# Gated relational graph convolution, then masked graph attention with layer normalisation

A Trainium2 kernel in raw Bass, and a series of changes to it. Each change is traced through the code, then its result is given.

Sixty-four graphs run as 16 groups of four, and each step of `steps` works on five consecutive groups, `a` the newest to `e` the oldest. The sync engine loads inputs into rings indexed by `slot` (four entries) and stores results from `out_sb`, which like most working buffers is indexed by `half` (two entries). The tensor engine does the products and transposes into eight PSUM banks, the scalar engine the tanh, exp and PSUM copies, the vector engine the masks, maxima and statistics, and GpSimd the small normalisation terms and the output. Each stage has a semaphore that rises by one per group, and a reader or re-user waits for a group's `done` count on it or on a semaphore raised later. A second pass with the other relations' messages runs only if `adj` holds a value above 1.

## The inputs

The reference program's inputs, by name, type and shape:

~~~text
x: float32 [64, 128, 128]
adj: int32 [64, 128, 128]
nodemask: float32 [64, 128]
L0_gnn_W_fwd: float32 [128, 128]
L0_gnn_W_bwd: float32 [128, 128]
L0_gnn_W_loop: float32 [128, 128]
L0_gnn_Wg_fwd: float32 [128, 128]
L0_gnn_Wg_bwd: float32 [128, 128]
L0_gnn_Wg_loop: float32 [128, 128]
L0_gnn_b_fwd: float32 [39, 128]
L0_gnn_b_bwd: float32 [39, 128]
L0_gnn_b_loop: float32 [1, 128]
L0_gnn_bg_fwd: float32 [39, 128]
L0_gnn_bg_bwd: float32 [39, 128]
L0_gnn_bg_loop: float32 [1, 128]
L1_gnn_W: float32 [128, 128]
L1_gnn_a: float32 [256]
~~~

## The kernel

This version passes the check below.

~~~python
import concourse.bass as bass
from concourse import mybir
from contextlib import ExitStack
F32 = mybir.dt.float32
BF16 = mybir.dt.bfloat16
I32 = mybir.dt.int32
ALU = mybir.AluOpType
ACT = mybir.ActivationFunctionType
X_AXIS = mybir.AxisListType.X
B, N, D = 64, 128, 128
G = 4
GROUPS = B // G
RING = 4
AGES = 5
RELATIONS = 39
EPS = 1e-5
SLOPE = 0.2
MASKED = -2.0 ** 126
FLOOR = -1e30
WARM_PRODUCTS = (7, 3)
PARTS = 3
TERMS = PARTS * G * 2
class Group:
    def __init__(self, quad, offset, live=True):
        self.quad, self.offset, self.live = quad, offset, live
        self.slot = offset % RING
        self.half = offset % 2
        self.done = RING * quad + offset + 1
        self.loads = 16 * (quad + offset // RING + 1)
        self.stores = 16 * (2 * quad + offset // 2 + 2)
    def back(self, n):
        return Group(self.quad, self.offset - n)
def steps(engine, quad0, body, after_first=None):
    def step(quad, j, k):
        groups = []
        for age in range(AGES):
            live = k is None or 0 <= k - age < GROUPS
            groups.append(Group(quad, j - age, live))
        body(*groups)
    for k in range(RING):
        step(quad0, k, k)
        if k == 0 and after_first:
            after_first()
    with engine.Fori(quad0 + 1, quad0 + GROUPS // RING) as quad:
        for j in range(RING):
            step(quad, j, None)
    for j in range(AGES - 1):
        step(quad0 + GROUPS // RING, j, GROUPS + j)
def wait_reuse(engine, semaphore, count):
    if not isinstance(count, int) or count > 0:
        engine.wait_ge(semaphore, count)
def gnn_kernel(nc, x_both, adj, loop_weights, loop_biases, w_dir, wT_dir, wgT_dir, rel_bias, att_weights,
               selectors, out):
    extra_dram = nc.dram_tensor("relation_messages", [N, B, D], F32, kind="Internal").ap()
    ctx = ExitStack()
    with ctx:
        def sb(name, shape, dt=F32):
            return ctx.enter_context(nc.sbuf_tensor(name, shape, dt))
        def sem(name):
            return ctx.enter_context(nc.semaphore(name))
        x_sb = sb("x_sb", [128, RING, 2, G, 128])
        adj_sb = sb("adj_sb", [N, RING, G, N], I32)
        extra_sb = sb("extra_sb", [N, RING, G, D])
        gate_sb = sb("gate_sb", [N, 2, G, D])
        vals_sb = sb("vals_sb", [N, 2, G, D])
        one_sb = sb("one_sb", [N, 2, G, N])
        zero_sb = sb("zero_sb", [N, RING, G, N], BF16)
        sum_sb = sb("sum_sb", [N, 2, G, D])
        y_sb = sb("y_sb", [N, RING, G, D])
        stats1 = sb("stats1", [N, 2, G, 6])
        mv1 = sb("mv1", [N, 2, G, 2])
        norm1 = sb("norm1", [N, RING, 2, G])
        yT_sb = sb("yT_sb", [D, 2, G, N])
        wh_sb = sb("wh_sb", [N, RING, G, D + 2])
        parts_sb = sb("parts_sb", [N, 2, PARTS, G, 2], BF16)
        rest_sb = sb("rest_sb", [N, 2, G, 2])
        rows_sb = sb("rows_sb", [TERMS, 2, N], BF16)
        slope_sb = sb("slope_sb", [N, 2, G, N])
        logit_sb = sb("logit_sb", [N, 2, G, N])
        rowmax = sb("rowmax", [N, 2, G])
        negmax = sb("negmax", [N, 2, G])
        e_sb = sb("e_sb", [N, 2, G, N])
        rowsum = sb("rowsum", [N, 2, G])
        safesum = sb("safesum", [N, 2, G])
        y_scale = sb("y_scale", [N, 2, G])
        eT_sb = sb("eT_sb", [N, 2, G, N])
        z_sb = sb("z_sb", [N, 2, G, D])
        stats2 = sb("stats2", [N, 2, G, 6])
        mv2 = sb("mv2", [N, 2, G, 2])
        norm2 = sb("norm2", [N, 2, 5, G])
        out_sb = sb("out_sb", [N, 2, G, D])
        adj_over = sb("adj_over", [N, 2, G, N])
        adj_sum = sb("adj_sum", [N, 2])
        adj_total = sb("adj_total", [N, 1])
        adj_high = sb("adj_high", [N, 1])
        flag_sb = sb("flag_sb", [1, 1], I32)
        ident_bf = sb("ident_bf", [128, 128], BF16)
        masked_ident = sb("masked_ident", [128, 128], BF16)
        sel_f = sb("sel_f", [TERMS, 2, G, N])
        sel = sb("sel", [TERMS, 2, G, N], BF16)
        ones_f = sb("ones_f", [128, 1])
        ones_bf = sb("ones_bf", [128, 128], BF16)
        zeros_f = sb("zeros_f", [128, 128])
        zero_cols = sb("zero_cols", [N, G, 2])
        neg_one = sb("neg_one", [N, 1])
        act_warm = sb("act_warm", [N, 1])
        neg_half = sb("neg_half", [N, G])
        eps_sb = sb("eps_sb", [N, G])
        loop_in = sb("loop_in", [D, 3 * D])
        whg = sb("whg", [D, 2 * D])
        att_in = sb("att_in", [D, 4 * D + 4])
        w1u = sb("w1u", [D, D + 2])
        wdir_sb = sb("wdir_sb", [D, 2, D])
        wgTdir_sb = sb("wgTdir_sb", [D, 2, D])
        whg_dir = sb("whg_dir", [D, 2, 2 * D])
        bias_in = sb("bias_in", [128, 2 * D])
        bias_rest = sb("bias_rest", [128, 2 * D])
        bias_part = sb("bias_part", [128, PARTS, 2 * D], BF16)
        bias_bf = sb("bias_bf", [128, 2 * D], BF16)
        rel_adj = sb("rel_adj", [N, N], I32)
        rel_xT = sb("rel_xT", [D, N])
        rel_adjf = sb("rel_adjf", [N, N])
        rel_adjT = sb("rel_adjT", [N, N])
        rel_hg = sb("rel_hg", [N, 2, 2 * D])
        rel_rows = sb("rel_rows", [N, 2, 2 * D])
        rel_pre = sb("rel_pre", [N, 2, 2 * D])
        rel_gate = sb("rel_gate", [N, 2, D])
        rel_mask = sb("rel_mask", [N, 2, N])
        rel_vals = sb("rel_vals", [N, 2, D])
        rel_id = sb("rel_id", [N, 1])
        rel_out = sb("rel_out", [N, D])
        w_sb, wgT_sb, wT_sb = (loop_in[:, i * D:(i + 1) * D] for i in range(3))
        ident, centre_sb, watt_sb = (att_in[:, i * D:(i + 1) * D] for i in range(3))
        a_sb = att_in[:, 3 * D:3 * D + 2]
        w1u_raw = att_in[:, 3 * D + 2:4 * D + 4]
        def bank(name, free=(512,), dt=F32):
            return ctx.enter_context(nc.psum_tensor(name, [128, *free], dt))
        ps_t0 = bank("ps_t0", (G, 128))
        ps_t1 = bank("ps_t1", (G, 128))
        ps_hg = [bank(f"ps_hg{i}", (2, 256)) for i in range(2)]
        ps_o = bank("ps_o", (G, 128))
        ps_w0 = bank("ps_w0")
        ps_w1 = bank("ps_w1")
        ps_m = bank("ps_m", (G, 128))
        wh_ps = [t[:, 0:2 * (D + 2)].rearrange("p (b d) -> p b d", b=2) for t in (ps_w0, ps_w1)]
        rows_ps = ps_w0[0:TERMS, 384:448].bitcast(BF16)
        logit_ps = ps_w1[:, :].rearrange("p (b d) -> p b d", b=G)
        s_x = [sem(f"x_in{i}") for i in range(RING)]
        s_adj = [sem(f"adj_in{i}") for i in range(RING)]
        s_extra = [sem(f"extra_in{i}") for i in range(RING)]
        s_stored = [sem(f"stored{i}") for i in range(2)]
        s_w0, s_w1 = sem("loop_weights_in"), sem("loop_biases_in")
        s_w2, s_w3 = sem("attention_weights_in"), sem("selectors_in")
        names = ("hg_ready0 hg_ready1 gate_ready0 gate_ready1 vals0_ready vals_ready one_ready zero_ready over_ready total_ready "
                 "o_ready sum_ready y_ready stats1_ready mv1_ready var1_ready rstd1_ready "
                 "yT_ready yT_copied wh_ready0 wh_ready1 wh_copied hi_ready rest_ready mid_ready parts_ready "
                 "rows_ready rows_copied logit_ready slope_ready lrelu_ready rowmax_ready negmax_ready e_ready eT_ready "
                 "eT_copied m_ready safesum_ready y_scale_ready square_ready eps_ready z_ready stats2_ready mv2_ready negmean2_ready var2_ready "
                 "rstd2_ready out_ready")
        s = {name: sem(name) for name in names.split()}
        s_const = sem("constants_ready")
        s_setup_pe = sem("setup_products")
        s_setup_dve = sem("setup_copies")
        s_flag = sem("flag_steps")
        s_dir_in, s_dir_pe, s_dir_dve = sem("dir_weights_in"), sem("dir_products"), sem("dir_copies")
        s_rel_in, s_rel_rows, s_rel_store = sem("rel_in"), sem("rel_rows_in"), sem("rel_stored")
        s_rel_pe, s_rel_dve, s_rel_act = sem("rel_products"), sem("rel_vector"), sem("rel_gates")
        REL_PE = RELATIONS + 5
        REL_DVE = 4 * RELATIONS + 4
        LOOP_COPIES = 8
        block = ctx.enter_context(nc.Block())
        @block.sync
        def _(sp):
            QUADS = GROUPS // RING
            def load(g, first):
                wait_reuse(sp, s["vals_ready"], g.back(RING).done)
                wait_reuse(sp, s["y_ready"], g.back(RING).done)
                wait_reuse(sp, s["zero_ready"], g.back(RING).done)
                wait_reuse(sp, s["one_ready"], g.back(RING).done)
                wait_reuse(sp, s["over_ready"], g.back(RING).done)
                at = RING * (g.quad - first) + g.offset
                sp.dma_start(x_sb[:, g.slot].rearrange("p t b n -> p (t b n)"), x_both[:, bass.ds(at, 1), :])\
                    .then_inc(s_x[g.slot], 16)
                sp.dma_start(adj_sb[:, g.slot], adj[:, bass.ds(at * G, G), :]).then_inc(s_adj[g.slot], 16)
                if first:
                    sp.dma_start(extra_sb[:, g.slot], extra_dram[:, bass.ds(at * G, G), :])\
                        .then_inc(s_extra[g.slot], 16)
            def store(g, first):
                at = RING * (g.quad - first) + g.offset
                sp.wait_ge(s["out_ready"], g.done)
                sp.dma_start(out[:, bass.ds(at * G, G), :], out_sb[:, g.half]).then_inc(s_stored[g.half], 16)
            def run(first):
                load(Group(first, 0), first)
                load(Group(first, 1), first)
                for j in range(RING):
                    load(Group(first, j + 2), first)
                with sp.Fori(first + 1, first + QUADS - 1) as quad:
                    for j in range(RING):
                        load(Group(quad, j + 2), first)
                        store(Group(quad, j - RING), first)
                last = first + QUADS - 1
                for j in range(RING):
                    if j < 2:
                        load(Group(last, j + 2), first)
                    store(Group(last, j - RING), first)
                for j in range(RING):
                    store(Group(last, j), first)
                end = Group(last, RING - 1)
                for g in (end.back(1), end):
                    sp.wait_ge(s_stored[g.half], g.stores)
            for half in s_stored:
                sp.sem_inc(half, 16)
            sp.dma_start(loop_in[:, :], loop_weights).then_inc(s_w0, 16)
            run(0)
            sp.wait_ge(s_flag, 4)
            some = sp.value_load(flag_sb[0:1, 0:1], min_val=0, max_val=N)
            with sp.If(some > 0):
                sp.dma_start(wdir_sb[:, :, :], w_dir).then_inc(s_dir_in, 16)
                sp.dma_start(wgTdir_sb[:, :, :], wgT_dir).then_inc(s_dir_in, 16)
                sp.dma_start(whg_dir[:, :, 0:D], wT_dir).then_inc(s_dir_in, 16)
                with sp.Fori(0, B) as b:
                    group, graph = b // G, b % G
                    wait_reuse(sp, s_rel_store, 16 * b)
                    sp.dma_start(rel_xT[:, :], x_both[:, bass.ds(group, 1), bass.ds(graph * N + G * D, N)])\
                        .then_inc(s_rel_in, 16)
                    sp.dma_start(rel_adj[:, :], adj[:, bass.ds(b, 1), :]).then_inc(s_rel_in, 16)
                    with sp.Fori(0, RELATIONS) as r:
                        sp.wait_ge(s_rel_act, RELATIONS * b + r)
                        sp.wait_ge(s_rel_pe, REL_PE * b + r + 4)
                        sp.dma_start(rel_rows[:, :, :].rearrange("p a d -> p (a d)"),
                                     rel_bias[bass.ds(r, 1), :].broadcast_to([128, 4 * D]))\
                            .then_inc(s_rel_rows, 16)
                    sp.wait_ge(s_rel_dve, REL_DVE * (b + 1))
                    sp.dma_start(extra_dram[:, bass.ds(b, 1), :], rel_out[:, :]).then_inc(s_rel_store, 16)
                sp.wait_ge(s_rel_store, 16 * B)
                run(QUADS)
        @block.tensor
        def _(pe):
            def warm(products):
                for _ in range(products):
                    nc.tensor.matmul(ps_m[:, :, :], ones_bf[:, :], ones_bf[:, :].unsqueeze(1).broadcast_to([128, G, 128]),
                                     start=True, stop=True)
            pe.wait_ge(s_const, 4)
            warm(WARM_PRODUCTS[0])
            pe.wait_ge(s_w0, 16)
            nc.tensor.matmul(ps_o[:, 0, :], w_sb, wgT_sb, start=True, stop=True).then_inc(s_setup_pe, 1)
            warm(WARM_PRODUCTS[1])
            pe.wait_ge(s_w2, 16)
            nc.tensor.matmul(ps_m[:, 0, 0:2], watt_sb, a_sb, start=True, stop=True).then_inc(s_setup_pe, 1)
            pe.wait_ge(s_setup_dve, LOOP_COPIES)
            def attention_weights():
                pe.wait_ge(s_setup_dve, LOOP_COPIES + 2)
                nc.tensor.matmul(ps_m[:, 1:3, :].rearrange("p a b -> p (a b)")[:, 0:D + 2], centre_sb, w1u_raw,
                                 start=True, stop=True).then_inc(s_setup_pe, 1)
            both_biases = bias_bf[0:96, :].unsqueeze(1).broadcast_to([96, 2, 2 * D])
            def h_g(a, p):
                nc.tensor.matmul(ps_hg[p][:, :, :], ones_bf[0:96, :], both_biases, start=True, stop=False)
                for i in range(2):
                    last = nc.tensor.matmul(ps_hg[p][:, i, :], x_sb[:, a.slot, 1, 2 * p + i, :], whg[:, :],
                                            start=False, stop=(i == 1))
                last.then_inc(s[f"hg_ready{p}"], 1)
            def body(a, b, c, d, e):
                if a.live:
                    pe.wait_ge(s_x[a.slot], a.loads)
                    wait_reuse(pe, s["vals0_ready"], b.done)
                    h_g(a, 0)
                if b.live:
                    pe.wait_ge(s["one_ready"], b.done)
                    pe.wait_ge(s["vals_ready"], b.done)
                    wait_reuse(pe, s["y_ready"], c.done)
                    for i in range(G):
                        last = nc.tensor.matmul(ps_o[:, i, :], one_sb[:, b.half, i, :], vals_sb[:, b.half, i, :],
                                                start=True, stop=True)
                    last.then_inc(s["o_ready"], 1)
                if a.live and not d.live:
                    h_g(a, 1)
                if c.live:
                    pe.wait_ge(s["parts_ready"], c.done)
                    pe.wait_ge(s["wh_copied"], c.done)
                    nc.tensor.transpose(rows_ps, parts_sb[:, c.half].rearrange("n p b t -> n (p b t)"),
                                        ident_bf[:, :]).then_inc(s["rows_ready"], 1)
                if d.live:
                    pe.wait_ge(s["e_ready"], d.done)
                    wait_reuse(pe, s["eT_copied"], e.done)
                    for i in range(G):
                        last = nc.tensor.transpose(ps_t1[:, i, :], e_sb[:, d.half, i, :], ident)
                    last.then_inc(s["eT_ready"], 1)
                if c.live:
                    pe.wait_ge(s["zero_ready"], c.done)
                    pe.wait_ge(s["rows_copied"], c.done)
                    nc.tensor.matmul(logit_ps, masked_ident[:, :], zero_sb[:, c.slot], start=True, stop=False)
                    nc.tensor.matmul(logit_ps, rows_sb[:, c.half, :], sel[:, 0], start=False, stop=False)
                    for i in range(G):
                        last = nc.tensor.matmul(logit_ps[:, i, :], sel[:, 1, i, :], rows_sb[:, c.half, :],
                                                start=False, stop=(i == G - 1))
                    last.then_inc(s["logit_ready"], 1)
                if b.live:
                    pe.wait_ge(s["y_ready"], b.done)
                    wait_reuse(pe, s["yT_copied"], c.done)
                    for i in range(G):
                        last = nc.tensor.transpose(ps_t0[:, i, :], y_sb[:, b.slot, i, :], ident)
                    last.then_inc(s["yT_ready"], 1)
                if d.live:
                    pe.wait_ge(s["eT_copied"], d.done)
                    wait_reuse(pe, s["z_ready"], e.done)
                    for i in range(G):
                        last = nc.tensor.matmul(ps_m[:, i, :], eT_sb[:, d.half, i, :], wh_sb[:, d.slot, i, 0:D],
                                                start=True, stop=True)
                    last.then_inc(s["m_ready"], 1)
                if b.live:
                    pe.wait_ge(s["yT_copied"], b.done)
                    wait_reuse(pe, s["rows_copied"], c.done)
                    for p in range(2):
                        if p == 1:
                            wait_reuse(pe, s["lrelu_ready"], c.done)
                        for i in range(2):
                            last = nc.tensor.matmul(wh_ps[p][:, i, :], yT_sb[:, b.half, 2 * p + i, :], w1u[:, :],
                                                    start=True, stop=True)
                        last.then_inc(s[f"wh_ready{p}"], 1)
                if a.live and d.live:
                    h_g(a, 1)
            steps(pe, 0, body, attention_weights)
            pe.wait_ge(s_flag, 2)
            pe.wait_ge(s["yT_copied"], GROUPS)
            nc.tensor.matmul(ps_t0[0:1, 0, 0:1], adj_high[:, :], ones_f[:, :], start=True, stop=True)\
                .then_inc(s_flag, 1)
            pe.wait_ge(s_flag, 4)
            some = pe.value_load(flag_sb[0:1, 0:1], min_val=0, max_val=N)
            with pe.If(some > 0):
                pe.wait_ge(s_dir_in, 48)
                for i in range(2):
                    last = nc.tensor.matmul(ps_o[:, i, :], wdir_sb[:, i, :], wgTdir_sb[:, i, :], start=True, stop=True)
                last.then_inc(s_dir_pe, 1)
                pe.wait_ge(s_dir_dve, 1)
                with pe.Fori(0, B) as b:
                    pe.wait_ge(s_rel_in, 32 * b + 32)
                    pe.wait_ge(s_rel_dve, REL_DVE * b + 1)
                    nc.tensor.transpose(ps_t1[:, 0, :], rel_adjf[:, :], ident).then_inc(s_rel_pe, 1)
                    for i in range(2):
                        nc.tensor.matmul(ps_hg[i][:, 0, :], rel_xT[:, :], whg_dir[:, i, :], start=True, stop=True)\
                            .then_inc(s_rel_pe, 1)
                    nc.tensor.matmul(ps_o[:, 0, :], zeros_f[:, :], zeros_f[:, :], start=True, stop=False)\
                        .then_inc(s_rel_pe, 1)
                    with pe.Fori(0, RELATIONS) as r:
                        pe.wait_ge(s_rel_dve, REL_DVE * b + 4 * r + 7)
                        nc.tensor.matmul(ps_o[:, 0, :], rel_mask[:, 0, :], rel_vals[:, 0, :], start=False, stop=False)
                        nc.tensor.matmul(ps_o[:, 0, :], rel_mask[:, 1, :], rel_vals[:, 1, :], start=False, stop=False)\
                            .then_inc(s_rel_pe, 1)
                    nc.tensor.matmul(ps_o[:, 0, :], zeros_f[:, :], zeros_f[:, :], start=False, stop=True)\
                        .then_inc(s_rel_pe, 1)
                    pe.wait_ge(s_rel_dve, REL_DVE * (b + 1))
                steps(pe, GROUPS // RING, body)
        @block.scalar
        def _(act):
            act.dma_start(bias_in[:, :], loop_biases.broadcast_to([128, 2 * D])).then_inc(s_w1, 16)
            act.dma_start(att_in[:, 0:4 * D + 2], att_weights).then_inc(s_w2, 16)
            act.dma_start(sel_f[:, :, :, :], selectors.rearrange("r (c b n) -> r c b n", c=2, b=G)).then_inc(s_w3, 16)
            act.wait_ge(s_const, 4)
            nc.scalar.activation(act_warm[:, :], neg_one[:, :], ACT.Tanh, scale=0.5)
            def gates(a, p):
                act.wait_ge(s[f"hg_ready{p}"], a.done)
                nc.scalar.activation(gate_sb[:, a.half, 2 * p:2 * p + 2, :], ps_hg[p][:, :, D:2 * D],
                                     ACT.Tanh, scale=0.5).then_inc(s[f"gate_ready{p}"], 1)
            def body(a, b, c, d, e):
                if d.live:
                    act.wait_ge(s["negmax_ready"], d.done)
                    for i in range(G):
                        last = nc.scalar.activation(e_sb[:, d.half, i, :], logit_sb[:, d.half, i, :], ACT.Exp,
                                                    bias=negmax[:, d.half, i:i + 1],
                                                    accum_out=rowsum[:, d.half, i:i + 1])
                    last.then_inc(s["e_ready"], 1)
                if c.live:
                    act.wait_ge(s["rows_ready"], c.done)
                    wait_reuse(act, s["logit_ready"], e.done)
                    nc.scalar.copy(rows_sb[:, c.half, :], rows_ps).then_inc(s["rows_copied"], 1)
                if a.live:
                    wait_reuse(act, s["vals_ready"], c.done)
                    gates(a, 0)
                if d.live:
                    act.wait_ge(s["eT_ready"], d.done)
                    nc.scalar.copy(eT_sb[:, d.half], ps_t1[:, :, :]).then_inc(s["eT_copied"], 1)
                if c.live:
                    act.wait_ge(s["logit_ready"], c.done)
                    wait_reuse(act, s["lrelu_ready"], e.done)
                    nc.scalar.mul(slope_sb[:, c.half], logit_ps, SLOPE).then_inc(s["slope_ready"], 1)
                if b.live:
                    act.wait_ge(s["yT_ready"], b.done)
                    wait_reuse(act, s["wh_ready1"], b.back(2).done)
                    nc.scalar.copy(yT_sb[:, b.half], ps_t0[:, :, :]).then_inc(s["yT_copied"], 1)
                if a.live:
                    if not d.live:
                        gates(a, 1)
                    act.wait_ge(s_adj[a.slot], a.loads)
                    wait_reuse(act, s["total_ready"], c.done)
                    nc.scalar.activation(adj_over[:, a.half], adj_sb[:, a.slot], ACT.Relu, bias=neg_one[:, :],
                                         accum_out=adj_sum[:, a.half:a.half + 1]).then_inc(s["over_ready"], 1)
                if b.live:
                    act.wait_ge(s["rstd1_ready"], b.done)
                    for i in range(G):
                        if i % 2 == 0:
                            act.wait_ge(s[f"wh_ready{i // 2}"], b.done)
                        last = nc.scalar.mul(wh_sb[:, b.slot, i, :], wh_ps[i // 2][:, i % 2, :],
                                             norm1[:, b.slot, 1, i:i + 1])
                    last.then_inc(s["wh_copied"], 1)
                if a.live and d.live:
                    gates(a, 1)
            steps(act, 0, body)
            act.wait_ge(s_flag, 4)
            some = act.value_load(flag_sb[0:1, 0:1], min_val=0, max_val=N)
            with act.If(some > 0):
                with act.Fori(0, B) as b:
                    with act.Fori(0, RELATIONS) as r:
                        act.wait_ge(s_rel_dve, REL_DVE * b + 4 * r + 5)
                        nc.scalar.activation(rel_gate[:, :, :], rel_pre[:, :, D:2 * D], ACT.Tanh, scale=0.5)\
                            .then_inc(s_rel_act, 1)
                steps(act, GROUPS // RING, body)
        @block.vector
        def _(dve):
            nc.vector.memset(bias_bf[:, :], 0.0).then_inc(s_const, 1)
            nc.vector.memset(ones_bf[:, :], 1.0).then_inc(s_const, 1)
            nc.vector.memset(neg_one[:, :], -1.0).then_inc(s_const, 1)
            dve.wait_ge(s_w1, 16)
            nc.vector.tensor_scalar(bias_in[:, 0:D], bias_in[:, 0:D], 0.5, None, ALU.mult).then_inc(s_setup_dve, 1)
            dve.wait_ge(s_setup_dve, 1)
            nc.vector.tensor_copy(bias_part[:, 0, :], bias_in[:, :]).then_inc(s_setup_dve, 1)
            dve.wait_ge(s_setup_dve, 2)
            nc.vector.tensor_tensor(bias_rest[:, :], bias_in[:, :], bias_part[:, 0, :], ALU.subtract)\
                .then_inc(s_setup_dve, 1)
            dve.wait_ge(s_setup_dve, 3)
            nc.vector.tensor_copy(bias_part[:, 1, :], bias_rest[:, :]).then_inc(s_setup_dve, 1)
            dve.wait_ge(s_setup_dve, 4)
            nc.vector.tensor_tensor(bias_part[:, 2, :], bias_rest[:, :], bias_part[:, 1, :], ALU.subtract)\
                .then_inc(s_setup_dve, 1)
            dve.wait_ge(s_setup_dve, 5)
            dve.wait_ge(s_const, 4)
            for part in range(PARTS):
                row = 32 * part
                last = nc.vector.tensor_copy(bias_bf[row:row + 1, :], bias_part[row:row + 1, part, :])
            last.then_inc(s_setup_dve, 1)
            dve.wait_ge(s_w0, 16)
            nc.vector.tensor_scalar(whg[:, 0:D], wT_sb, 0.5, None, ALU.mult).then_inc(s_setup_dve, 1)
            dve.wait_ge(s_setup_pe, 1)
            nc.vector.tensor_copy(whg[:, D:2 * D], ps_o[:, 0, :]).then_inc(s_setup_dve, 1)
            dve.wait_ge(s_w2, 16)
            nc.vector.tensor_copy(ident_bf[:, :], ident)
            nc.vector.tensor_scalar(masked_ident[:, :], ident, MASKED, None, ALU.mult)
            dve.wait_ge(s_w3, 16)
            nc.vector.tensor_copy(sel[:, :, :, :], sel_f[:, :, :, :]).then_inc(s_setup_dve, 1)
            dve.wait_ge(s_setup_pe, 2)
            nc.vector.tensor_copy(w1u_raw[:, D:D + 2], ps_m[:, 0, 0:2]).then_inc(s_setup_dve, 1)
            def attention_weights():
                dve.wait_ge(s_setup_pe, 3)
                nc.vector.tensor_copy(w1u[:, :], ps_m[:, 1:3, :].rearrange("p a b -> p (a b)")[:, 0:D + 2])\
                    .then_inc(s_setup_dve, 1)
            def values(a, p):
                dve.wait_ge(s[f"gate_ready{p}"], a.done)
                return nc.vector.scalar_tensor_tensor(
                    vals_sb[:, a.half, 2 * p:2 * p + 2, :], gate_sb[:, a.half, 2 * p:2 * p + 2, :], 1.0,
                    ps_hg[p][:, :, 0:D], ALU.add, ALU.mult)
            def body(a, b, c, d, e, extra=False):
                if a.live:
                    dve.wait_ge(s_adj[a.slot], a.loads)
                    wait_reuse(dve, s["o_ready"], c.done)
                    nc.vector.tensor_scalar(one_sb[:, a.half], adj_sb[:, a.slot], 1, None, ALU.is_equal)\
                        .then_inc(s["one_ready"], 1)
                    wait_reuse(dve, s["logit_ready"], a.back(RING).done)
                    nc.vector.tensor_scalar(zero_sb[:, a.slot], adj_sb[:, a.slot], 0, None, ALU.is_equal)\
                        .then_inc(s["zero_ready"], 1)
                if e.live:
                    dve.wait_ge(s_const, 4)
                    dve.wait_ge(s["stats2_ready"], e.done)
                    for i in range(G):
                        last = nc.vector.bn_aggr(mv2[:, e.half, i, :], stats2[:, e.half, i, :])
                    last.then_inc(s["mv2_ready"], 1)
                if b.live:
                    dve.wait_ge(s["o_ready"], b.done)
                    messages = ps_o[:, :, :]
                    if extra:
                        dve.wait_ge(s_extra[b.slot], b.loads - 16 * (GROUPS // RING))
                        nc.vector.tensor_tensor(sum_sb[:, b.half], ps_o[:, :, :], extra_sb[:, b.slot], ALU.add)\
                            .then_inc(s["sum_ready"], 1)
                        dve.wait_ge(s["sum_ready"], b.done - GROUPS)
                        messages = sum_sb[:, b.half]
                    nc.vector.scalar_tensor_tensor(y_sb[:, b.slot], messages, 0.0, x_sb[:, b.slot, 0], ALU.max, ALU.add)\
                        .then_inc(s["y_ready"], 1)
                if b.live:
                    dve.wait_ge(s["y_ready"], b.done)
                    for i in range(G):
                        last = nc.vector.bn_stats(stats1[:, b.half, i, :], y_sb[:, b.slot, i, :])
                    last.then_inc(s["stats1_ready"], 1)
                if a.live:
                    values(a, 0).then_inc(s["vals0_ready"], 1)
                if b.live:
                    dve.wait_ge(s_const, 4)
                    dve.wait_ge(s["stats1_ready"], b.done)
                    for i in range(G):
                        last = nc.vector.bn_aggr(mv1[:, b.half, i, :], stats1[:, b.half, i, :])
                    last.then_inc(s["mv1_ready"], 1)
                if c.live:
                    dve.wait_ge(s["slope_ready"], c.done)
                    wait_reuse(dve, s["e_ready"], e.done)
                    nc.vector.tensor_tensor(logit_sb[:, c.half], logit_ps, slope_sb[:, c.half], ALU.max)\
                        .then_inc(s["lrelu_ready"], 1)
                if d.live:
                    dve.wait_ge(s["e_ready"], d.done)
                    if not c.live:
                        dve.wait_ge(s["square_ready"], d.back(2).done)
                    nc.vector.tensor_scalar(safesum[:, d.half, :], rowsum[:, d.half, :], 0.5, None, ALU.max)\
                        .then_inc(s["safesum_ready"], 1)
                if c.live:
                    dve.wait_ge(s["lrelu_ready"], c.done)
                    nc.vector.tensor_reduce(rowmax[:, c.half, :], logit_sb[:, c.half], X_AXIS, ALU.max)\
                        .then_inc(s["rowmax_ready"], 1)
                if d.live:
                    dve.wait_ge(s["safesum_ready"], d.done)
                    dve.wait_ge(s["rstd1_ready"], d.done)
                    nc.vector.tensor_tensor(y_scale[:, d.half, :], safesum[:, d.half, :], norm1[:, d.slot, 1, :], ALU.mult)\
                        .then_inc(s["y_scale_ready"], 1)
                if c.live:
                    dve.wait_ge(s["rowmax_ready"], c.done)
                    nc.vector.tensor_scalar(negmax[:, c.half, :], rowmax[:, c.half, :], FLOOR, -1.0,
                                            ALU.max, ALU.mult).then_inc(s["negmax_ready"], 1)
                if d.live:
                    dve.wait_ge(s["y_scale_ready"], d.done)
                    dve.wait_ge(s["m_ready"], d.done)
                    if not c.live:
                        dve.wait_ge(s["out_ready"], d.back(2).done)
                    for i in range(G):
                        last = nc.vector.scalar_tensor_tensor(z_sb[:, d.half, i, :], y_sb[:, d.slot, i, :],
                                                              y_scale[:, d.half, i:i + 1], ps_m[:, i, :],
                                                              ALU.mult, ALU.add)
                    last.then_inc(s["z_ready"], 1)
                if a.live:
                    values(a, 1).then_inc(s["vals_ready"], 1)
                if d.live:
                    dve.wait_ge(s["z_ready"], d.done)
                    for i in range(G):
                        last = nc.vector.bn_stats(stats2[:, d.half, i, :], z_sb[:, d.half, i, :])
                    last.then_inc(s["stats2_ready"], 1)
            steps(dve, 0, body, attention_weights)
            dve.wait_ge(s["total_ready"], GROUPS)
            nc.vector.memset(ones_f[:, :], 1.0).then_inc(s_flag, 1)
            nc.vector.tensor_scalar(adj_high[:, :], adj_total[:, :], 0.0, None, ALU.is_gt).then_inc(s_flag, 1)
            dve.wait_ge(s_flag, 3)
            nc.vector.tensor_copy(flag_sb[:, :], ps_t0[0:1, 0, 0:1]).then_inc(s_flag, 1)
            dve.wait_ge(s_flag, 4)
            some = dve.value_load(flag_sb[0:1, 0:1], min_val=0, max_val=N)
            with dve.If(some > 0):
                nc.vector.memset(zeros_f[:, :], 0.0)
                dve.wait_ge(s_dir_pe, 1)
                nc.vector.tensor_copy(whg_dir[:, :, D:2 * D], ps_o[:, 0:2, :]).then_inc(s_dir_dve, 1)
                with dve.Fori(0, B) as b:
                    dve.wait_ge(s_rel_in, 32 * b + 32)
                    nc.vector.tensor_copy(rel_adjf[:, :], rel_adj[:, :]).then_inc(s_rel_dve, 1)
                    dve.wait_ge(s_rel_pe, REL_PE * b + 3)
                    nc.vector.tensor_copy(rel_adjT[:, :], ps_t1[:, 0, :])
                    nc.vector.tensor_copy(rel_hg[:, 0, :], ps_hg[0][:, 0, :])
                    nc.vector.tensor_copy(rel_hg[:, 1, :], ps_hg[1][:, 0, :]).then_inc(s_rel_dve, 1)
                    nc.vector.memset(rel_id[:, :], 1.0).then_inc(s_rel_dve, 1)
                    with dve.Fori(0, RELATIONS) as r:
                        dve.wait_ge(s_rel_dve, REL_DVE * b + 4 * r + 3)
                        nc.vector.tensor_scalar(rel_id[:, :], rel_id[:, :], 1.0, None, ALU.add).then_inc(s_rel_dve, 1)
                        dve.wait_ge(s_rel_rows, 16 * (RELATIONS * b + r) + 16)
                        nc.vector.tensor_tensor(rel_pre[:, :, :], rel_hg[:, :, :], rel_rows[:, :, :], ALU.add)\
                            .then_inc(s_rel_dve, 1)
                        dve.wait_ge(s_rel_dve, REL_DVE * b + 4 * r + 5)
                        dve.wait_ge(s_rel_pe, REL_PE * b + r + 4)
                        nc.vector.tensor_scalar(rel_mask[:, 0, :], rel_adjT[:, :], rel_id[:, :], 0.5,
                                                ALU.is_equal, ALU.mult)
                        nc.vector.tensor_scalar(rel_mask[:, 1, :], rel_adjf[:, :], rel_id[:, :], 0.5,
                                                ALU.is_equal, ALU.mult).then_inc(s_rel_dve, 1)
                        dve.wait_ge(s_rel_act, RELATIONS * b + r + 1)
                        nc.vector.scalar_tensor_tensor(rel_vals[:, :, :], rel_gate[:, :, :], 1.0,
                                                       rel_pre[:, :, 0:D], ALU.add, ALU.mult).then_inc(s_rel_dve, 1)
                    dve.wait_ge(s_rel_pe, REL_PE * (b + 1))
                    wait_reuse(dve, s_rel_store, 16 * b)
                    nc.vector.tensor_copy(rel_out[:, :], ps_o[:, 0, :]).then_inc(s_rel_dve, 1)
                def body_extra(a, b, c, d, e):
                    body(a, b, c, d, e, extra=True)
                steps(dve, GROUPS // RING, body_extra)
        @block.gpsimd
        def _(pool):
            nc.gpsimd.memset(neg_half[:, :], -0.5)
            nc.gpsimd.memset(zero_cols[:, :, :], 0.0)
            nc.gpsimd.memset(adj_total[:, :], 0.0)
            nc.gpsimd.memset(eps_sb[:, :], EPS).then_inc(s_const, 1)
            pool.wait_ge(s_const, 4)
            def body(a, b, c, d, e):
                if c.live:
                    e_cols = wh_sb[:, c.slot, :, D:D + 2]
                    pool.wait_ge(s["wh_copied"], c.done)
                    wait_reuse(pool, s["rows_ready"], e.done)
                    nc.gpsimd.tensor_tensor(parts_sb[:, c.half, 0], e_cols, zero_cols[:, :, :], ALU.add)\
                        .then_inc(s["hi_ready"], 1)
                    pool.wait_ge(s["hi_ready"], c.done)
                    nc.gpsimd.tensor_tensor(rest_sb[:, c.half], e_cols, parts_sb[:, c.half, 0], ALU.subtract)\
                        .then_inc(s["rest_ready"], 1)
                    pool.wait_ge(s["rest_ready"], c.done)
                    nc.gpsimd.tensor_tensor(parts_sb[:, c.half, 1], rest_sb[:, c.half], zero_cols[:, :, :], ALU.add)\
                        .then_inc(s["mid_ready"], 1)
                    pool.wait_ge(s["mid_ready"], c.done)
                    nc.gpsimd.tensor_tensor(parts_sb[:, c.half, 2], rest_sb[:, c.half], parts_sb[:, c.half, 1],
                                            ALU.subtract).then_inc(s["parts_ready"], 1)
                if e.live:
                    pool.wait_ge(s_stored[e.half], e.back(2).stores)
                    pool.wait_ge(s["safesum_ready"], e.done)
                    nc.gpsimd.tensor_tensor(norm2[:, e.half, 0, :], safesum[:, e.half, :], safesum[:, e.half, :], ALU.mult)\
                        .then_inc(s["square_ready"], 1)
                    pool.wait_ge(s["square_ready"], e.done)
                    nc.gpsimd.tensor_tensor(norm2[:, e.half, 1, :], norm2[:, e.half, 0, :], eps_sb[:, :], ALU.mult)\
                        .then_inc(s["eps_ready"], 1)
                    pool.wait_ge(s["eps_ready"], e.done)
                    pool.wait_ge(s["mv2_ready"], e.done)
                    nc.gpsimd.tensor_tensor(norm2[:, e.half, 3, :], mv2[:, e.half, :, 1], norm2[:, e.half, 1, :], ALU.add)\
                        .then_inc(s["var2_ready"], 1)
                    nc.gpsimd.tensor_scalar(norm2[:, e.half, 2, :], mv2[:, e.half, :, 0], -1.0, 1.0, ALU.mult, ALU.mult)\
                        .then_inc(s["negmean2_ready"], 1)
                    pool.wait_ge(s["var2_ready"], e.done)
                    nc.gpsimd.tensor_tensor(norm2[:, e.half, 4, :], norm2[:, e.half, 3, :], neg_half[:, :], ALU.pow)\
                        .then_inc(s["rstd2_ready"], 1)
                if b.live:
                    pool.wait_ge(s["mv1_ready"], b.done)
                    nc.gpsimd.tensor_tensor(norm1[:, b.slot, 0, :], mv1[:, b.half, :, 1], eps_sb[:, :], ALU.add)\
                        .then_inc(s["var1_ready"], 1)
                    pool.wait_ge(s["var1_ready"], b.done)
                    nc.gpsimd.tensor_tensor(norm1[:, b.slot, 1, :], norm1[:, b.slot, 0, :], neg_half[:, :], ALU.pow)\
                        .then_inc(s["rstd1_ready"], 1)
                if a.live:
                    pool.wait_ge(s["over_ready"], a.done)
                    wait_reuse(pool, s["total_ready"], b.done)
                    nc.gpsimd.tensor_tensor(adj_total[:, :], adj_total[:, :], adj_sum[:, a.half:a.half + 1], ALU.add)\
                        .then_inc(s["total_ready"], 1)
                if e.live:
                    pool.wait_ge(s_const, 4)
                    pool.wait_ge(s["rstd2_ready"], e.done)
                    pool.wait_ge(s["negmean2_ready"], e.done)
                    for i in range(G):
                        last = nc.gpsimd.tensor_scalar(out_sb[:, e.half, i, :], z_sb[:, e.half, i, :],
                                                       norm2[:, e.half, 2, i:i + 1], norm2[:, e.half, 4, i:i + 1],
                                                       ALU.add, ALU.mult)
                    last.then_inc(s["out_ready"], 1)
            steps(pool, 0, body)
            pool.wait_ge(s_flag, 4)
            some = pool.value_load(flag_sb[0:1, 0:1], min_val=0, max_val=N)
            with pool.If(some > 0):
                steps(pool, GROUPS // RING, body)
def kernel(x, adj, nodemask, L0_gnn_W_fwd, L0_gnn_W_bwd, L0_gnn_W_loop, L0_gnn_Wg_fwd, L0_gnn_Wg_bwd,
           L0_gnn_Wg_loop, L0_gnn_b_fwd, L0_gnn_b_bwd, L0_gnn_b_loop, L0_gnn_bg_fwd, L0_gnn_bg_bwd,
           L0_gnn_bg_loop, L1_gnn_W, L1_gnn_a):
    import numpy as np
    import concourse.bacc as bacc
    from concourse.bass_utils import run_bass_kernel_spmd
    selectors = np.zeros((PARTS, G, 2, 2, G, N), np.float32)
    for b in range(G):
        for which in range(2):
            selectors[:, b, which, which, b, :] = 1.0
    grouped = np.asarray(x).reshape(GROUPS, G, N, D)
    x_both = np.stack([grouped.transpose(2, 0, 1, 3), grouped.transpose(3, 0, 1, 2)], axis=2)
    identity = np.eye(D, dtype=np.float32)
    def beside(*parts):
        return np.concatenate([np.asarray(t) for t in parts], axis=1)
    def stacked(fwd, bwd):
        return np.stack([np.asarray(fwd), np.asarray(bwd)], axis=1)
    arrays = {
        "x_both": x_both.reshape(128, GROUPS, 2 * G * 128), "adj": np.asarray(adj).transpose(1, 0, 2),
        "loop_weights": beside(L0_gnn_W_loop, np.asarray(L0_gnn_Wg_loop).T, np.asarray(L0_gnn_W_loop).T),
        "loop_biases": beside(L0_gnn_b_loop, L0_gnn_bg_loop),
        "w_dir": stacked(L0_gnn_W_fwd, L0_gnn_W_bwd),
        "wT_dir": stacked(np.asarray(L0_gnn_W_fwd).T, np.asarray(L0_gnn_W_bwd).T),
        "wgT_dir": stacked(np.asarray(L0_gnn_Wg_fwd).T, np.asarray(L0_gnn_Wg_bwd).T),
        "rel_bias": beside(L0_gnn_b_fwd, L0_gnn_bg_fwd, L0_gnn_b_bwd, L0_gnn_bg_bwd),
        "att_weights": beside(identity, identity - np.float32(1.0 / D), L1_gnn_W, np.asarray(L1_gnn_a).reshape(2, D).T,
                              np.asarray(L1_gnn_W).T),
        "selectors": selectors.reshape(TERMS, 2 * G * N),
    }
    arrays = {name: np.ascontiguousarray(a) for name, a in arrays.items()}
    nc = bacc.Bacc("TRN2", target_bir_lowering=False, num_devices=1)
    ins = [nc.dram_tensor(name, a.shape, mybir.dt.from_np(a.dtype), kind="ExternalInput").ap()
           for name, a in arrays.items()]
    out = nc.dram_tensor("out", (N, B, D), F32, kind="ExternalOutput").ap()
    gnn_kernel(nc, *ins, out)
    r = run_bass_kernel_spmd(nc, [arrays], core_ids=[0])
    return np.ascontiguousarray(r.results[0]["out"].transpose(1, 0, 2))
~~~

## The check

Each version is built for the chip and then run in the instruction-level simulator with its race detector on. The run must end, and the outputs must be finite and agree with the reference within bounds. A version can fail by a data race (a PSUM bank conflict among them), a semaphore race, a deadlock, NaN or inf, wrong values, a read of memory that it has not written, or a refusal by the build. The simulator fills memory that was never written with NaN and refuses most reads of bytes that still belong to an earlier tile.

## Change 1, to the kernel above

~~~diff
--- before.py
+++ after.py
@@ -252,6 +252,7 @@
                 pe.wait_ge(s_setup_dve, LOOP_COPIES + 2)
                 nc.tensor.matmul(ps_m[:, 1:3, :].rearrange("p a b -> p (a b)")[:, 0:D + 2], centre_sb, w1u_raw,
                                  start=True, stop=True).then_inc(s_setup_pe, 1)
+                pe.wait_ge(s_setup_dve, LOOP_COPIES + 3)
             both_biases = bias_bf[0:96, :].unsqueeze(1).broadcast_to([96, 2, 2 * D])
             def h_g(a, p):
                 nc.tensor.matmul(ps_hg[p][:, :, :], ones_bf[0:96, :], both_biases, start=True, stop=False)
@@ -272,8 +273,6 @@
                         last = nc.tensor.matmul(ps_o[:, i, :], one_sb[:, b.half, i, :], vals_sb[:, b.half, i, :],
                                                 start=True, stop=True)
                     last.then_inc(s["o_ready"], 1)
-                if a.live and not d.live:
-                    h_g(a, 1)
                 if c.live:
                     pe.wait_ge(s["parts_ready"], c.done)
                     pe.wait_ge(s["wh_copied"], c.done)
@@ -307,6 +306,8 @@
                         last = nc.tensor.matmul(ps_m[:, i, :], eT_sb[:, d.half, i, :], wh_sb[:, d.slot, i, 0:D],
                                                 start=True, stop=True)
                     last.then_inc(s["m_ready"], 1)
+                if a.live:
+                    h_g(a, 1)
                 if b.live:
                     pe.wait_ge(s["yT_copied"], b.done)
                     wait_reuse(pe, s["rows_copied"], c.done)
@@ -317,8 +318,6 @@
                             last = nc.tensor.matmul(wh_ps[p][:, i, :], yT_sb[:, b.half, 2 * p + i, :], w1u[:, :],
                                                     start=True, stop=True)
                         last.then_inc(s[f"wh_ready{p}"], 1)
-                if a.live and d.live:
-                    h_g(a, 1)
             steps(pe, 0, body, attention_weights)
             pe.wait_ge(s_flag, 2)
             pe.wait_ge(s["yT_copied"], GROUPS)
@@ -388,12 +387,12 @@
                     wait_reuse(act, s["wh_ready1"], b.back(2).done)
                     nc.scalar.copy(yT_sb[:, b.half], ps_t0[:, :, :]).then_inc(s["yT_copied"], 1)
                 if a.live:
-                    if not d.live:
-                        gates(a, 1)
                     act.wait_ge(s_adj[a.slot], a.loads)
                     wait_reuse(act, s["total_ready"], c.done)
                     nc.scalar.activation(adj_over[:, a.half], adj_sb[:, a.slot], ACT.Relu, bias=neg_one[:, :],
                                          accum_out=adj_sum[:, a.half:a.half + 1]).then_inc(s["over_ready"], 1)
+                if a.live:
+                    gates(a, 1)
                 if b.live:
                     act.wait_ge(s["rstd1_ready"], b.done)
                     for i in range(G):
@@ -402,8 +401,6 @@
                         last = nc.scalar.mul(wh_sb[:, b.slot, i, :], wh_ps[i // 2][:, i % 2, :],
                                              norm1[:, b.slot, 1, i:i + 1])
                     last.then_inc(s["wh_copied"], 1)
-                if a.live and d.live:
-                    gates(a, 1)
             steps(act, 0, body)
             act.wait_ge(s_flag, 4)
             some = act.value_load(flag_sb[0:1, 0:1], min_val=0, max_val=N)
@@ -441,14 +438,14 @@
             nc.vector.tensor_scalar(whg[:, 0:D], wT_sb, 0.5, None, ALU.mult).then_inc(s_setup_dve, 1)
             dve.wait_ge(s_setup_pe, 1)
             nc.vector.tensor_copy(whg[:, D:2 * D], ps_o[:, 0, :]).then_inc(s_setup_dve, 1)
-            dve.wait_ge(s_w2, 16)
-            nc.vector.tensor_copy(ident_bf[:, :], ident)
-            nc.vector.tensor_scalar(masked_ident[:, :], ident, MASKED, None, ALU.mult)
-            dve.wait_ge(s_w3, 16)
-            nc.vector.tensor_copy(sel[:, :, :, :], sel_f[:, :, :, :]).then_inc(s_setup_dve, 1)
-            dve.wait_ge(s_setup_pe, 2)
-            nc.vector.tensor_copy(w1u_raw[:, D:D + 2], ps_m[:, 0, 0:2]).then_inc(s_setup_dve, 1)
             def attention_weights():
+                dve.wait_ge(s_w2, 16)
+                nc.vector.tensor_copy(ident_bf[:, :], ident)
+                nc.vector.tensor_scalar(masked_ident[:, :], ident, MASKED, None, ALU.mult)
+                dve.wait_ge(s_w3, 16)
+                nc.vector.tensor_copy(sel[:, :, :, :], sel_f[:, :, :, :]).then_inc(s_setup_dve, 1)
+                dve.wait_ge(s_setup_pe, 2)
+                nc.vector.tensor_copy(w1u_raw[:, D:D + 2], ps_m[:, 0, 0:2]).then_inc(s_setup_dve, 1)
                 dve.wait_ge(s_setup_pe, 3)
                 nc.vector.tensor_copy(w1u[:, :], ps_m[:, 1:3, :].rearrange("p a b -> p (a b)")[:, 0:D + 2])\
                     .then_inc(s_setup_dve, 1)
~~~

The change moves the vector engine's copies into `ident_bf`, `masked_ident`, `sel` and `w1u_raw` into `attention_weights`, adds a tensor-engine wait there, and gives `h_g(a, 1)` and `gates(a, 1)` one position each. Two things are to be checked: whether every `s_setup_dve` and `s_setup_pe` count awaited in `attention_weights` is reachable, and whether `h_g(a, 1)`, `gates(a, 1)` and `values(a, 1)` form no wait cycle while the pipeline fills.

`LOOP_COPIES` is 8, and the eighth increment of `s_setup_dve` is the copy into `whg[:, D:2 * D]`, still ahead of `steps`. In `attention_weights` the copies into `sel`, `w1u_raw` and `w1u` raise it to 9, 10 and 11. The tensor engine brings `s_setup_pe` to 2 before its steps, and to 3 with the product that waits for 10. That product stands before the new wait for 11, so 10, 3 and 11 are reached in turn. Step 0 uses none of these copies.

In step 0 both `h_g` calls precede `attention_weights`, so both `gates` and both `values` calls finish and the vector engine reaches its own part. From step 1 on the waits ahead of `h_g(a, 1)` are, besides the load of `a`, for `y_ready`, `rows_copied`, `eT_copied` and earlier groups' counts, all raised ahead of `gates(a, 1)` and `values(a, 1)` on their engines. `gates(a, 1)` stands before the `wh_sb` copies, and the `wh_ps` products they wait for follow `h_g(a, 1)`. Nothing ahead of `h_g(a, 1)` needs `gate_ready1` of the same group, so no circle closes.

Verdict: it passes the check.

Result: the version passed the check.

## Change 2, to the kernel above

~~~diff
--- before.py
+++ after.py
@@ -17,7 +17,8 @@
 SLOPE = 0.2
 MASKED = -2.0 ** 126
 FLOOR = -1e30
-WARM_PRODUCTS = (7, 3)
+WARM_PRODUCTS = (7, 3, 8)
+SHARED = 2
 PARTS = 3
 TERMS = PARTS * G * 2
 class Group:
@@ -156,7 +157,7 @@
                  "yT_ready yT_copied wh_ready0 wh_ready1 wh_copied hi_ready rest_ready mid_ready parts_ready "
                  "rows_ready rows_copied logit_ready slope_ready lrelu_ready rowmax_ready negmax_ready e_ready eT_ready "
                  "eT_copied m_ready safesum_ready y_scale_ready square_ready eps_ready z_ready stats2_ready mv2_ready negmean2_ready var2_ready "
-                 "rstd2_ready out_ready")
+                 "rstd2_ready out_ready out_rest_ready")
         s = {name: sem(name) for name in names.split()}
         s_const = sem("constants_ready")
         s_setup_pe = sem("setup_products")
@@ -203,9 +204,11 @@
                     if j < 2:
                         load(Group(last, j + 2), first)
                     store(Group(last, j - RING), first)
+                end = Group(last, RING - 1)
                 for j in range(RING):
+                    if j == RING - 1:
+                        sp.wait_ge(s["out_rest_ready"], end.done // GROUPS)
                     store(Group(last, j), first)
-                end = Group(last, RING - 1)
                 for g in (end.back(1), end):
                     sp.wait_ge(s_stored[g.half], g.stores)
             for half in s_stored:
@@ -238,7 +241,7 @@
         def _(pe):
             def warm(products):
                 for _ in range(products):
-                    nc.tensor.matmul(ps_m[:, :, :], ones_bf[:, :], ones_bf[:, :].unsqueeze(1).broadcast_to([128, G, 128]),
+                    nc.tensor.matmul(ps_o[:, :, :], ones_bf[:, :], ones_bf[:, :].unsqueeze(1).broadcast_to([128, G, 128]),
                                      start=True, stop=True)
             pe.wait_ge(s_const, 4)
             warm(WARM_PRODUCTS[0])
@@ -307,6 +310,8 @@
                         last = nc.tensor.matmul(ps_m[:, i, :], eT_sb[:, d.half, i, :], wh_sb[:, d.slot, i, 0:D],
                                                 start=True, stop=True)
                     last.then_inc(s["m_ready"], 1)
+                if a.live and d.live:
+                    h_g(a, 1)
                 if b.live:
                     pe.wait_ge(s["yT_copied"], b.done)
                     wait_reuse(pe, s["rows_copied"], c.done)
@@ -317,8 +322,9 @@
                             last = nc.tensor.matmul(wh_ps[p][:, i, :], yT_sb[:, b.half, 2 * p + i, :], w1u[:, :],
                                                     start=True, stop=True)
                         last.then_inc(s[f"wh_ready{p}"], 1)
-                if a.live and d.live:
-                    h_g(a, 1)
+                if c.live and not a.live:
+                    pe.wait_ge(s["y_ready"], GROUPS * ((c.done - 1) // GROUPS + 1))
+                    warm(WARM_PRODUCTS[2])
             steps(pe, 0, body, attention_weights)
             pe.wait_ge(s_flag, 2)
             pe.wait_ge(s["yT_copied"], GROUPS)
@@ -394,6 +400,8 @@
                     wait_reuse(act, s["total_ready"], c.done)
                     nc.scalar.activation(adj_over[:, a.half], adj_sb[:, a.slot], ACT.Relu, bias=neg_one[:, :],
                                          accum_out=adj_sum[:, a.half:a.half + 1]).then_inc(s["over_ready"], 1)
+                if a.live and d.live:
+                    gates(a, 1)
                 if b.live:
                     act.wait_ge(s["rstd1_ready"], b.done)
                     for i in range(G):
@@ -402,8 +410,6 @@
                         last = nc.scalar.mul(wh_sb[:, b.slot, i, :], wh_ps[i // 2][:, i % 2, :],
                                              norm1[:, b.slot, 1, i:i + 1])
                     last.then_inc(s["wh_copied"], 1)
-                if a.live and d.live:
-                    gates(a, 1)
             steps(act, 0, body)
             act.wait_ge(s_flag, 4)
             some = act.value_load(flag_sb[0:1, 0:1], min_val=0, max_val=N)
@@ -460,9 +466,6 @@
             def body(a, b, c, d, e, extra=False):
                 if a.live:
                     dve.wait_ge(s_adj[a.slot], a.loads)
-                    wait_reuse(dve, s["o_ready"], c.done)
-                    nc.vector.tensor_scalar(one_sb[:, a.half], adj_sb[:, a.slot], 1, None, ALU.is_equal)\
-                        .then_inc(s["one_ready"], 1)
                     wait_reuse(dve, s["logit_ready"], a.back(RING).done)
                     nc.vector.tensor_scalar(zero_sb[:, a.slot], adj_sb[:, a.slot], 0, None, ALU.is_equal)\
                         .then_inc(s["zero_ready"], 1)
@@ -483,6 +486,10 @@
                         messages = sum_sb[:, b.half]
                     nc.vector.scalar_tensor_tensor(y_sb[:, b.slot], messages, 0.0, x_sb[:, b.slot, 0], ALU.max, ALU.add)\
                         .then_inc(s["y_ready"], 1)
+                if a.live:
+                    wait_reuse(dve, s["o_ready"], c.done)
+                    nc.vector.tensor_scalar(one_sb[:, a.half], adj_sb[:, a.slot], 1, None, ALU.is_equal)\
+                        .then_inc(s["one_ready"], 1)
                 if b.live:
                     dve.wait_ge(s["y_ready"], b.done)
                     for i in range(G):
@@ -537,6 +544,16 @@
                     for i in range(G):
                         last = nc.vector.bn_stats(stats2[:, d.half, i, :], z_sb[:, d.half, i, :])
                     last.then_inc(s["stats2_ready"], 1)
+                if e.live and not d.live:
+                    dve.wait_ge(s_const, 4)
+                    dve.wait_ge(s_stored[e.half], e.back(2).stores)
+                    dve.wait_ge(s["negmean2_ready"], e.done)
+                    dve.wait_ge(s["rstd2_ready"], e.done)
+                    for i in range(SHARED, G):
+                        last = nc.vector.tensor_scalar(out_sb[:, e.half, i, :], z_sb[:, e.half, i, :],
+                                                       norm2[:, e.half, 2, i:i + 1], norm2[:, e.half, 4, i:i + 1],
+                                                       ALU.add, ALU.mult)
+                    last.then_inc(s["out_rest_ready"], 1)
             steps(dve, 0, body, attention_weights)
             dve.wait_ge(s["total_ready"], GROUPS)
             nc.vector.memset(ones_f[:, :], 1.0).then_inc(s_flag, 1)
@@ -634,7 +651,7 @@
                     pool.wait_ge(s_const, 4)
                     pool.wait_ge(s["rstd2_ready"], e.done)
                     pool.wait_ge(s["negmean2_ready"], e.done)
-                    for i in range(G):
+                    for i in range(G if d.live else SHARED):
                         last = nc.gpsimd.tensor_scalar(out_sb[:, e.half, i, :], z_sb[:, e.half, i, :],
                                                        norm2[:, e.half, 2, i:i + 1], norm2[:, e.half, 4, i:i + 1],
                                                        ALU.add, ALU.mult)
~~~

The change sends the warm-up products to `ps_o`, adds more at the tail, reorders `h_g(a, 1)`, `gates(a, 1)` and `one_sb`, and splits the last group's `out_sb` between two engines. Two things are to be checked: whether the last store waits for both engines' parts of `out_sb`, and whether `ps_o` keeps each product until the vector engine has read it.

Only the step with `e` live and `d` not live, group 15's in the first pass, splits `out_sb`. GpSimd then writes graphs 0 and 1 and brings `out_ready` to 16; the vector engine writes graphs 2 and 3 and raises `out_rest_ready` to 1. The last store waits for `out_ready` at 16 and for `end.done // GROUPS`, which is 16 // 16 = 1. Both parts are in place before the store.

In the setup the tensor engine issues seven warm products into `ps_o`, then the product of `w_sb` and `wgT_sb` into `ps_o[:, 0, :]`, which raises `s_setup_pe` to 1. `warm(WARM_PRODUCTS[1])` follows with three more products over all of `ps_o`. Its next waits, for `s_w2` and `s_setup_dve`, come after those three.

The vector engine copies `ps_o[:, 0, :]` into `whg[:, D:2 * D]` after `s_setup_pe` at 1, a count that covers the first eight products only. The last three write the bank while it may be reading. The Trainium skill ("PSUM — Partial Sum Buffer") makes a tensor-engine write beside a vector-engine read of one bank and quadrant a collision, and the product can be overwritten with sums of ones.

Verdict: it fails with a data race.

Result: the version failed with a data race.

~~~text
PsumBankConflict: PSUM bank conflict (core 0): DVE READ(ps_o) and the earlier PE WRITE(ps_o) both use PSUM bank 4, partitions 0-31, and nothing orders them: the earlier instruction is PE instruction #11 and engine DVE is only synchronized with PE instructions through #8. Two engines may not access one 2048-byte PSUM bank within the same 32-partition quadrant at the same time, reads included and whether or not their bytes overlap (here partitions 0-127 on PE and 0-127 on DVE): the bank is one single-ported RAM per partition and the hardware does not arbitrate. On trn2 the NEFF runs to completion and NRT reports TRAINIUM_NC_ERROR_TYPE_PSUM_COLLISION (NRT_EXEC_COMPLETED_WITH_ERR, code 1004), a colliding read can return corrupted data and a colliding Activation or DVE write is mostly dropped; measured for every pairing of a PE write, an Activation read or write and a DVE read or write in one block, clean across quadrants and across banks. Order the two with a semaphore wait, or put them on different banks. (neuron-cc's scheduler fences such pairs, in a pass concourse does not run; Tile serializes the accesses to each PSUM bank.)
[cut]
~~~

## Change 3, to the kernel above

~~~diff
--- before.py
+++ after.py
@@ -84,7 +84,7 @@
         safesum = sb("safesum", [N, 2, G])
         y_scale = sb("y_scale", [N, 2, G])
         eT_sb = sb("eT_sb", [N, 2, G, N])
-        z_sb = sb("z_sb", [N, 2, G, D])
+        z_sb = sb("z_sb", [N, RING, G, D])
         stats2 = sb("stats2", [N, 2, G, 6])
         mv2 = sb("mv2", [N, 2, G, 2])
         norm2 = sb("norm2", [N, 2, 5, G])
@@ -307,6 +307,8 @@
                         last = nc.tensor.matmul(ps_m[:, i, :], eT_sb[:, d.half, i, :], wh_sb[:, d.slot, i, 0:D],
                                                 start=True, stop=True)
                     last.then_inc(s["m_ready"], 1)
+                if a.live and d.live:
+                    h_g(a, 1)
                 if b.live:
                     pe.wait_ge(s["yT_copied"], b.done)
                     wait_reuse(pe, s["rows_copied"], c.done)
@@ -317,8 +319,6 @@
                             last = nc.tensor.matmul(wh_ps[p][:, i, :], yT_sb[:, b.half, 2 * p + i, :], w1u[:, :],
                                                     start=True, stop=True)
                         last.then_inc(s[f"wh_ready{p}"], 1)
-                if a.live and d.live:
-                    h_g(a, 1)
             steps(pe, 0, body, attention_weights)
             pe.wait_ge(s_flag, 2)
             pe.wait_ge(s["yT_copied"], GROUPS)
@@ -394,6 +394,8 @@
                     wait_reuse(act, s["total_ready"], c.done)
                     nc.scalar.activation(adj_over[:, a.half], adj_sb[:, a.slot], ACT.Relu, bias=neg_one[:, :],
                                          accum_out=adj_sum[:, a.half:a.half + 1]).then_inc(s["over_ready"], 1)
+                if a.live and d.live:
+                    gates(a, 1)
                 if b.live:
                     act.wait_ge(s["rstd1_ready"], b.done)
                     for i in range(G):
@@ -402,8 +404,6 @@
                         last = nc.scalar.mul(wh_sb[:, b.slot, i, :], wh_ps[i // 2][:, i % 2, :],
                                              norm1[:, b.slot, 1, i:i + 1])
                     last.then_inc(s["wh_copied"], 1)
-                if a.live and d.live:
-                    gates(a, 1)
             steps(act, 0, body)
             act.wait_ge(s_flag, 4)
             some = act.value_load(flag_sb[0:1, 0:1], min_val=0, max_val=N)
@@ -526,7 +526,7 @@
                     if not c.live:
                         dve.wait_ge(s["out_ready"], d.back(2).done)
                     for i in range(G):
-                        last = nc.vector.scalar_tensor_tensor(z_sb[:, d.half, i, :], y_sb[:, d.slot, i, :],
+                        last = nc.vector.scalar_tensor_tensor(z_sb[:, d.slot, i, :], y_sb[:, d.slot, i, :],
                                                               y_scale[:, d.half, i:i + 1], ps_m[:, i, :],
                                                               ALU.mult, ALU.add)
                     last.then_inc(s["z_ready"], 1)
@@ -535,7 +535,7 @@
                 if d.live:
                     dve.wait_ge(s["z_ready"], d.done)
                     for i in range(G):
-                        last = nc.vector.bn_stats(stats2[:, d.half, i, :], z_sb[:, d.half, i, :])
+                        last = nc.vector.bn_stats(stats2[:, d.half, i, :], z_sb[:, d.slot, i, :])
                     last.then_inc(s["stats2_ready"], 1)
             steps(dve, 0, body, attention_weights)
             dve.wait_ge(s["total_ready"], GROUPS)
@@ -635,7 +635,7 @@
                     pool.wait_ge(s["rstd2_ready"], e.done)
                     pool.wait_ge(s["negmean2_ready"], e.done)
                     for i in range(G):
-                        last = nc.gpsimd.tensor_scalar(out_sb[:, e.half, i, :], z_sb[:, e.half, i, :],
+                        last = nc.gpsimd.tensor_scalar(out_sb[:, e.half, i, :], z_sb[:, e.slot, i, :],
                                                        norm2[:, e.half, 2, i:i + 1], norm2[:, e.half, 4, i:i + 1],
                                                        ALU.add, ALU.mult)
                     last.then_inc(s["out_ready"], 1)
~~~

The change gives `z_sb` `RING` entries indexed by `slot`, and moves `h_g(a, 1)` and `gates(a, 1)` ahead of the `wh_ps` products and the `wh_sb` copies when `d` is live. Two things are to be checked: whether every access to a group's `z_sb` entry uses one index and its reuse follows the last read, and whether the new order leaves no wait cycle through `hg_ready1` and `wh_copied`.

The writer uses `z_sb[:, d.slot, i, :]`, `bn_stats` the same, and GpSimd `z_sb[:, e.slot, i, :]`; a group's slot is the same number under either name. Group 4 rewrites group 0's entry in vector step 7. `bn_stats` of group 0 ran in step 3, and step 4 waits for its `stats2_ready`. GpSimd reads the entry in its step 4, then issues group 3's `parts_sb` work in step 5. That raises `parts_ready`, which leads through `rows_ready`, `rows_copied`, `logit_ready` and `slope_ready` to vector step 5. The Trainium skill ("GPSIMD Engine Reference") has an instruction complete when all eight cores have, and each core takes its shares in order. Reuse therefore follows the last read.

With `d` live, the tensor engine issues the `ps_m` products, then `h_g(a, 1)`, then the `wh_ps` products. The scalar engine takes `gates(a, 1)`, then the `wh_sb` copies. `h_g(a, 1)` follows waits for `vals_ready` of `b`, `y_ready` of `b` and `eT_copied` of `d`, none of which needs `gate_ready1` of `a` or `wh_copied` of `b`. Both engines meet `hg_ready1` before `wh_ready0`, so no cycle forms.

Verdict: it passes the check.

Result: the version passed the check.

## Change 4, on top of change 3

~~~diff
--- before.py
+++ after.py
@@ -535,7 +535,7 @@
                 if d.live:
                     dve.wait_ge(s["z_ready"], d.done)
                     for i in range(G):
-                        last = nc.vector.bn_stats(stats2[:, d.half, i, :], z_sb[:, d.slot, i, :])
+                        last = nc.vector.bn_stats(stats2[:, d.half, i, :], z_sb[:, d.half, i, :])
                     last.then_inc(s["stats2_ready"], 1)
             steps(dve, 0, body, attention_weights)
             dve.wait_ge(s["total_ready"], GROUPS)
~~~

The change makes the `bn_stats` that fills `stats2` index `z_sb` by `d.half` in place of `d.slot`. Two things are to be checked: whether the `z_sb` entry that `bn_stats` reads is the one written for that group before `z_ready`, and whether the statistics in `stats2` describe the same values that GpSimd normalises from `z_sb[:, e.slot]` into `out_sb`.

In the version it starts from, `z_sb` has four entries and the writer is `z_sb[:, d.slot, i, :]`. `bn_stats` now reads `z_sb[:, d.half, i, :]`, where half is the offset modulo 2 and slot is the offset modulo 4. Groups 0 and 1 have equal values. Group 2 is written to entry 2, raises `z_ready` to 3, and `bn_stats` reads entry 0. Entry 0 still holds group 0, since group 4 replaces it only in step 7 and this read is in step 5. Group 3 likewise reads group 1 from entry 1. The entry is initialised and its write is covered by `z_ready`, so the read is neither a race nor NaN.

GpSimd computes `out_sb` from `z_sb[:, e.slot, i, :]`, the group's own values. Its mean and scale come from `norm2`, built from `mv2`, which aggregates `stats2`. For group 2 these are group 0's mean and variance, of other graphs with their own `safesum` scale. The same holds for groups 3, 6, 7, 10, 11, 14 and 15, so eight of sixteen groups are normalised with foreign statistics and leave wrong values.

Verdict: it gives wrong values.

Result: the version gave wrong values.

~~~text
output 0 (64, 128, 128): relative error 4.491e-01 (under 2e-2 is asked for); farthest at (47, 78, 66): -17.421892166137695 for -3.2414073944091797
~~~

## Change 5, on top of change 3

~~~diff
--- before.py
+++ after.py
@@ -483,13 +483,19 @@
                         messages = sum_sb[:, b.half]
                     nc.vector.scalar_tensor_tensor(y_sb[:, b.slot], messages, 0.0, x_sb[:, b.slot, 0], ALU.max, ALU.add)\
                         .then_inc(s["y_ready"], 1)
+                if a.live:
+                    values(a, 0).then_inc(s["vals0_ready"], 1)
                 if b.live:
                     dve.wait_ge(s["y_ready"], b.done)
                     for i in range(G):
                         last = nc.vector.bn_stats(stats1[:, b.half, i, :], y_sb[:, b.slot, i, :])
                     last.then_inc(s["stats1_ready"], 1)
-                if a.live:
-                    values(a, 0).then_inc(s["vals0_ready"], 1)
+                if d.live:
+                    dve.wait_ge(s["e_ready"], d.done)
+                    if not c.live:
+                        dve.wait_ge(s["square_ready"], d.back(2).done)
+                    nc.vector.tensor_scalar(safesum[:, d.half, :], rowsum[:, d.half, :], 0.5, None, ALU.max)\
+                        .then_inc(s["safesum_ready"], 1)
                 if b.live:
                     dve.wait_ge(s_const, 4)
                     dve.wait_ge(s["stats1_ready"], b.done)
~~~

The change moves `values(a, 0)` ahead of the `bn_stats` into `stats1`, and inserts after that `bn_stats` a block that waits for `e_ready`, writes `safesum` and increments `safesum_ready`. Two things are to be checked: whether GpSimd's reads of `safesum` are ordered against every write of that half, and whether `safesum_ready` rises by exactly one per group, as the waits for `d.done` and `e.done` require.

The inserted block waits for `e_ready`. With `c` live, one step earlier the scalar engine waited for `rstd1_ready` before its `wh_sb` copies, and GpSimd raises that after its own wait for `square_ready` of the group two before `d`; without it the block waits for that `square_ready` itself. That older read is ordered. The diff deletes no other `safesum` block, though, so each group's half is written twice. GpSimd's read of group 0 asks for `safesum_ready` at 1, which the first write alone supplies.

The semaphore rises by two per group. After group 0 it is 2, so group 1's waits for 2 are met before group 1's `safesum` exists. That fault starts in step 4.

Step 3 breaks earlier, on the vector engine itself. Group 0's first write follows the `bn_stats` that raises `stats1_ready`. Between it and the second write come waits for `s_const`, `stats1_ready`, `slope_ready` and `e_ready`; none covers the first write, and `safesum_ready` is awaited only afterwards. The two writes of `safesum` are unordered, which the race detector refuses. Both store the same maximum of `rowsum` and 0.5, so this overlap alone would not harm a chip.

Verdict: it fails with a data race.

Result: the version failed with a data race.

~~~text
RaceCondition: Single-core race (core 0)
WRITE(safesum) without proper synchronization with prior op WRITE(safesum) which is DVE instruction #60, but this WRITE is only synchronized with DVE instructions through #59.
Prior Instruction I-2165 : DVE TensorScalarPtr wait:S[e_ready]>=1 out=[dt.float32@safesum_set:[[8, 128], [1, 4]]] in=[dt.float32@rowsum_set:[[8, 128], [1, 4]], 0.5] op0=AluOpType.max reverse0=False op1=AluOpType.bypass reverse1=False apply_transpose=False is_tensor_scalar_addr=False is_scalar_tensor_tensor=False is_tensor_tensor_scan=False negate_second_output=False  update:S[safesum_ready]++1
[cut]
~~~
